# A change to a kernel

A Trainium2 kernel in Tile. Each change is traced through the code before it is run; then its result is given, and at the end why.

## The inputs

The reference program's inputs, by name, type and shape:

~~~text
x: float32 [8, 256, 128]
ctx_1024: float32 [8, 256, 128]
g_xattn: float32 [4]
g_ffn: float32 [4]
L0_xattn_Wq: float32 [128, 128]
L0_xattn_bq: float32 [128]
L0_xattn_Wk: float32 [128, 128]
L0_xattn_bk: float32 [128]
L0_xattn_Wv: float32 [128, 128]
L0_xattn_bv: float32 [128]
L0_xattn_Wo: float32 [128, 128]
L0_xattn_bo: float32 [128]
L0_ffn_w_router: float32 [128]
L0_ffn_w_block: float32 [128, 128]
L1_xattn_Wv: float32 [128, 128]
L1_xattn_Wk: float32 [128, 128]
L1_xattn_Wq: float32 [128, 128]
L1_xattn_Wo: float32 [128, 128]
L1_xattn_bo: float32 [128]
L1_ffn_w_router: float32 [128, 8]
L1_ffn_fc1_w: float32 [8, 128, 256]
L1_ffn_fc2_w: float32 [8, 128, 128]
L1_ffn_gate_w: float32 [128, 256]
L1_ffn_up_w: float32 [128, 256]
L1_ffn_down_w: float32 [256, 128]
L2_xattn_Wq: float32 [128, 128]
L2_xattn_bq: float32 [128]
L2_xattn_Wk: float32 [128, 128]
L2_xattn_bk: float32 [128]
L2_xattn_Wv: float32 [128, 128]
L2_xattn_bv: float32 [128]
L2_xattn_Wo: float32 [128, 128]
L2_xattn_bo: float32 [128]
L2_ffn_gate_w: float32 [128, 8]
L2_ffn_gate_b: float32 [8]
L2_ffn_w1: float32 [8, 128, 512]
L2_ffn_b1: float32 [8, 512]
L2_ffn_w2: float32 [8, 512, 128]
L2_ffn_b2: float32 [8, 128]
L2_ffn_ws1: float32 [128, 512]
L2_ffn_bs1: float32 [512]
L2_ffn_ws2: float32 [512, 128]
L2_ffn_bs2: float32 [128]
L3_xattn_Wq: float32 [128, 128]
L3_xattn_bq: float32 [128]
L3_xattn_Wk: float32 [128, 128]
L3_xattn_bk: float32 [128]
L3_xattn_Wv: float32 [128, 128]
L3_xattn_bv: float32 [128]
L3_xattn_Wo: float32 [128, 128]
L3_xattn_bo: float32 [128]
L3_ffn_weight: float32 [128, 128]
L3_ffn_bias: float32 [128]
~~~

## The kernel

This version passes the check below. Parts that the changes do not touch are left out, as marked.

~~~python
from contextlib import ExitStack
import concourse.bass as bass
import concourse.tile as tile
from concourse import mybir
from concourse.masks import make_identity
from concourse._compat import with_exitstack
F32 = mybir.dt.float32
I32 = mybir.dt.int32
U32 = mybir.dt.uint32
AF = mybir.ActivationFunctionType
ALU = mybir.AluOpType
AX = mybir.AxisListType
PSUM = bass.MemoryType.PSUM
P = 128
NB = 8
S = 256
D = 128
NT = NB * S // P
H = 16
HD = 8
NL = 4
NG = 2
SCALE = 1.0 / HD**0.5
NEG = -1.0e30
LN_EPS = 1e-5
TOP_TOKENS = 192
TOP_QUERIES = 51
NE = 8
HID = 512
NCH = HID // P
ROW = D + 2
CAP = NB * S
TILES = (2 * NB * S + NE * (P - 1)) // P
SENT = NE * CAP + TILES * P
@with_exitstack
def tile_gated_cross_attention_stack(ctx: ExitStack, tc: tile.TileContext, ins: dict, out: bass.AP):
    nc = tc.nc
    const = ctx.enter_context(tc.tile_pool(name="const", bufs=1))
    big = ctx.enter_context(tc.tile_pool(name="big", bufs=2))
    work = ctx.enter_context(tc.tile_pool(name="work", bufs=6))
    small = ctx.enter_context(tc.tile_pool(name="small", bufs=3))
    heads = ctx.enter_context(tc.tile_pool(name="heads", bufs=4))
    moe = ctx.enter_context(tc.tile_pool(name="moe", bufs=4))
    dram = ctx.enter_context(tc.tile_pool(name="dram", bufs=1, space=bass.MemoryType.DRAM))
    ps1 = ctx.enter_context(tc.tile_pool(name="ps1", bufs=8, space=PSUM))
    def one_bank():
        return ps1.tile([P, 512], F32, tag="one", name="one")
    def work4(name, n):
        return work.tile([P, 1024], F32, tag="work4", name=name)[:, 0:n]
    def work1(name, n=256):
        return work.tile([P, 256], F32, tag="work1", name=name)[:, 0:n]
    def load(name, shape, eng=nc.sync):
        t = const.tile(shape, F32, tag=name, name=name)
        eng.dma_start(out=t, in_=ins[name])
        return t
    xs = const.tile([P, NT, D], F32, tag="xs", name="xs")
    x_tiles = ins["x"].rearrange("(t p) d -> p t d", p=P)
    for i in range(4):
        nc.sync.dma_start(out=xs[:, 4 * i : 4 * i + 4, :], in_=x_tiles[:, 4 * i : 4 * i + 4, :])
    wqk = big.tile([P, NL, 2, D], F32, tag="big", name="wqk")
    nc.scalar.dma_start(out=wqk, in_=ins["wqk"])
    ctxT = load("ctxT", [P, NB * S])
    bqk = const.tile([P, NL, 2, NG], F32, tag="bqk", name="bqk")
    nc.vector.memset(bqk, 0.0)
    for h in range(8):
        at = 32 * (h // 2) + 16 * (h % 2)
        nc.scalar.dma_start(
            out=bqk[at : at + HD], in_=ins["bqk"][32 * (h % 4) : 32 * (h % 4) + HD, :, :, h // 4 :: 2]
        )
    gates = const.tile([P, 2 * NL], F32, tag="gates", name="gates")
    nc.scalar.dma_start(out=gates, in_=ins["gates"].to_broadcast([P, 2 * NL]))
    wvo = load("wvo", [P, NL, 2, D])
    arows = big.tile([P, NL * 2, D], F32, tag="big", name="arows")
    nc.sync.dma_start(out=arows, in_=ins["rows"][:, 0 : 2 * NL, :].to_broadcast([P, NL * 2, D]))
    rows = const.tile([P, 4, D], F32, tag="rows", name="rows")
    nc.sync.dma_start(out=rows, in_=ins["rows"][:, 2 * NL :, :].to_broadcast([P, 4, D]))
    bv3 = const.tile([P, D], F32, tag="bv3", name="bv3")
    nc.sync.dma_start(out=bv3, in_=ins["rows"][:, 2 * NL - 2, :].to_broadcast([P, D]))
    bv = const.tile([P, NL], F32, tag="bv", name="bv")
    for l in range(NL):
        nc.sync.dma_start(out=bv[:, l : l + 1], in_=ins["rows"][0, 2 * l, :].unsqueeze(1))
    wr0 = load("wr0", [P, 1])
    wb0 = load("wb0", [P, D])
# ... lines 84 to 90 left out
    w1 = const.tile([P, 1, HID], F32, tag="w1", name="w1")
    nc.sync.dma_start(out=w1, in_=ins["w1"][:, NE:, :])
    b1 = load("b1", [P, NE + 1, NCH])
    w2 = const.tile([P, 1, NCH, D], F32, tag="w2", name="w2")
    nc.sync.dma_start(out=w2, in_=ins["w2"][:, NE:, :, :])
    b2 = load("b2", [NE, D])
    w3 = load("w3", [P, D])
    wqk3 = const.tile([P, 2, D], F32, tag="wqk3", name="wqk3")
    nc.sync.dma_start(out=wqk3, in_=ins["wqk"][:, NL - 1, :, :])
    ident = const.tile([P, P], F32, tag="ident", name="ident")
    make_identity(nc, ident)
    wqp = []
    for l in range(NL):
        t = const.tile([P, 2, H, 16], F32, tag=f"wqp{l}", name=f"wqp{l}")
        nc.gpsimd.memset(t, 0.0)
        for i in range(2):
            nc.gpsimd.tensor_copy(t[:, i, :, 0:HD], wqk[:, l, i, :].rearrange("p (h d) -> p h d", d=HD))
        wqp.append(t.rearrange("p i (g j) c -> p i g (j c)", g=NG))
    half = const.tile([P, 2], F32, tag="half", name="half")
    last = const.tile([P, 1], F32, tag="last", name="last")
    pick = const.tile([P, 2, 4], F32, tag="pick", name="pick")
    nc.gpsimd.memset(pick, 1.0)
    nc.gpsimd.affine_select(
        pick, pick, pattern=[[-16, 2], [-32, 4]], compare_op=ALU.is_ge, fill=0.0, base=0, channel_multiplier=1
    )
    nc.gpsimd.affine_select(
        pick, pick, pattern=[[16, 2], [32, 4]], compare_op=ALU.is_ge, fill=0.0, base=15, channel_multiplier=-1
    )
    nc.vector.tensor_reduce(half, pick, AX.X, ALU.max)
    pick = const.tile([P, 4], F32, tag="pick1", name="pick1")
    nc.gpsimd.memset(pick, 0.0)
    nc.gpsimd.affine_select(
        pick, pick, pattern=[[-32, 4]], compare_op=ALU.not_equal, fill=1.0, base=-31, channel_multiplier=1
    )
    nc.vector.tensor_reduce(last, pick, AX.X, ALU.max)
    bk = const.tile([P, NL, NG], F32, tag="bk", name="bk")
    nc.vector.tensor_scalar(bk, bqk[:, :, 1, :], last, None, ALU.add)
    bq = const.tile([P, 2, NL, NG], F32, tag="bq", name="bq")
    for s in range(2):
        nc.vector.tensor_scalar(bq[:, s], bqk[:, :, 0, :], half[:, s : s + 1], None, ALU.mult)
    ones = const.tile([P, 256], F32, tag="ones", name="ones")
    nc.gpsimd.memset(ones, 1.0)
    mean_w = const.tile([P, P], F32, tag="mean_w", name="mean_w")
    nc.gpsimd.memset(mean_w, 1.0 / S)
    eps = const.tile([P, 1], F32, tag="eps", name="eps")
    nc.gpsimd.memset(eps, LN_EPS)
    mask_q = const.tile([P, 256], F32, tag="mask_q", name="mask_q")
    nc.gpsimd.memset(mask_q, 0.0)
    d = mask_q[:, 128:256]
    nc.gpsimd.affine_select(d, d, pattern=[[-1, P]], compare_op=ALU.is_ge, fill=NEG, base=0, channel_multiplier=1)
    before = const.tile([P, 2, 256], F32, tag="before", name="before")
    nc.gpsimd.memset(before, 1.0)
    nc.gpsimd.affine_select(
        before, before, pattern=[[P, 2], [-1, 256]], compare_op=ALU.is_gt, fill=0.0, base=0, channel_multiplier=1
    )
    order = const.tile([P, NE], F32, tag="order", name="order")
    nc.gpsimd.iota(
        order, pattern=[[-1, NE]], base=NE, channel_multiplier=0, allow_small_or_imprecise_dtypes=True
    )
    prior = const.tile([P, P], F32, tag="prior", name="prior")
    nc.gpsimd.memset(prior, 1.0)
    nc.gpsimd.affine_select(
        prior, prior, pattern=[[1, P]], compare_op=ALU.is_gt, fill=0.0, base=0, channel_multiplier=-1
    )
    keep = const.tile([P, P], F32, tag="keep", name="keep")
    nc.gpsimd.memset(keep, 1.0)
    nc.gpsimd.memset(keep.rearrange("p (e t) -> p e t", t=NT)[:, :, 0], 0.0)
    def count(name, n, step, base=0, lanes=0):
        t = const.tile([P, n], F32, tag=name, name=name)
        nc.gpsimd.iota(
            t, pattern=[[step, n]], base=base, channel_multiplier=lanes, allow_small_or_imprecise_dtypes=True
        )
        return t
    region = count("region", NE, CAP)
    first = count("first", NE, 1)
    tiles = count("tiles", TILES, 1)
    lane = count("lane", 1, 1, 0, 1)
    token2 = count("token2", NT, 2 * P, 0, 2)
    sent = dram.tile([SENT, ROW], F32, tag="sent", name="sent")
    done = dram.tile([2 * NB * S + P, D], F32, tag="done", name="done")
    empty = const.tile([P, ROW], F32, tag="empty", name="empty")
    nc.gpsimd.memset(empty, -1.0)
    nc.gpsimd.iota(
        empty[:, D + 1 :], pattern=[[1, 1]], base=2 * NB * S, channel_multiplier=1, allow_small_or_imprecise_dtypes=True
    )
    nc.scalar.dma_start(
        out=sent.rearrange("(n p) c -> p n c", p=P), in_=empty.unsqueeze(1).to_broadcast([P, SENT // P, ROW])
    )
    wr0_all = const.tile([P, P], F32, tag="wr0_all", name="wr0_all")
    nc.gpsimd.tensor_copy(wr0_all, wr0.to_broadcast([P, P]))
    vaug = []
    for i in range(2):
        t = const.tile([P, 2, H, 32], F32, tag=f"vaug{i}", name=f"vaug{i}")
        nc.gpsimd.memset(t, 0.0)
        nc.gpsimd.memset(t[:, :, :, HD], 1.0)
        vaug.append(t)
    tg = const.tile([P, 2 * NL], F32, tag="tg", name="tg")
    nc.scalar.activation(tg, gates, AF.Tanh)
    ob = const.tile([P, NL, D], F32, tag="ob", name="ob")
    for l in range(NL):
        o = ob[:, l, :]
        if l < NL - 1:
            bv_all = work1("bv_all", P)
            nc.gpsimd.tensor_copy(bv_all, bv[:, l : l + 1].to_broadcast([P, P]))
            ps = one_bank()
            nc.tensor.matmul(ps[:, 0:D], lhsT=bv_all, rhs=wvo[:, l, 1, :], start=True, stop=True)
            nc.vector.tensor_tensor(o, ps[:, 0:D], arows[:, 2 * l + 1, :], ALU.add)
            nc.vector.tensor_scalar(o, o, tg[:, l : l + 1], None, ALU.mult)
        else:
            nc.vector.tensor_scalar(o, arows[:, 2 * l + 1, :], tg[:, l : l + 1], None, ALU.mult)
    one_row = ones[0:1, 0:P]
    xn = const.tile([P, NT, D], F32, tag="xn", name="xn")
    xnT = const.tile([P, NB * S], F32, tag="xnT", name="xnT")
    def row(i):
        return rows[0:1, i - 2 * NL, :]
    def layernorm(xn=xn):
        for blk in range(4):
            st = small.tile([P, 4, 6], F32, tag="st", name="st")
            mv = small.tile([P, 4, 2], F32, tag="mv", name="mv")
# ... lines 210 to 212 left out
            rs = small.tile([P, 4], F32, tag="rs", name="rs")
# ... lines 214 to 224 left out
    def attention(l, causal=False, chosen=None):
        qs, ks, es, nms, us, cos, pts = {}, {}, {}, {}, {}, {}, {}
        def strip(j):
            return slice(32 * j, 32 * j + 32)
        def add_bias(b):
            xb = xs[:, 2 * b : 2 * b + 2, :]
            nc.gpsimd.tensor_tensor(xb, xb, ob[:, l, :].unsqueeze(1).to_broadcast([P, 2, D]), ALU.add)
        def keys(m, g):
            ps = one_bank()
            nc.tensor.matmul(ps, lhsT=wqp[l][:, 1, g, :], rhs=ctxT[:, m * 512 : (m + 1) * 512], start=True, stop=True)
            t = heads.tile([P, 2, S], F32, tag="kT", name="kT")
            nc.scalar.activation(t.rearrange("p b k -> p (b k)"), ps, AF.Identity, bias=bk[:, l, g : g + 1])
            ks[m, g] = t
        def queries(m, g):
            ps = one_bank()
            nc.tensor.matmul(ps, lhsT=wqp[l][:, 0, g, :], rhs=xnT[:, m * 512 : (m + 1) * 512], start=True, stop=True)
            t = heads.tile([P, 2, 2, S], F32, tag="qT", name="qT")
            ps = ps.rearrange("p (b q) -> p b q", b=2)
            nc.scalar.activation(
                t[:, :, 0, :], ps, AF.Identity, bias=bq[:, 0, l, g : g + 1], scale=half[:, 0:1]
            )
            nc.vector.tensor_scalar(t[:, :, 1, :], ps, half[:, 1:2], bq[:, 1, l, g : g + 1], ALU.mult, ALU.add)
            qs[m, g] = t
        def vals(b):
            ps = one_bank()
            for c in range(2):
                nc.tensor.matmul(
                    ps[:, c * P : (c + 1) * P], lhsT=ctxT[:, b * S + c * P : b * S + (c + 1) * P],
                    rhs=wvo[:, l, 0, :], start=True, stop=True,
                )
            o = vaug[b % 2][:, :, :, 0:HD]
            ps = ps[:, 0:S].rearrange("p (c h d) -> p c h d", c=2, d=HD)
            if chosen is None:
                nc.scalar.copy(o, ps)
            else:
                for c in range(2):
                    nc.vector.tensor_tensor(o[:, c], ps[:, c], bv3.rearrange("p (h d) -> p h d", d=HD), ALU.add)
        def units(mb, wb, t):
            g, c, jp = t // 4, (t // 2) % 2, t % 2
            todo, after = [], []
            if mb is not None:
                if t % 4 == 0:
                    nms[mb, g] = small.tile([P, 4, 2, 2], F32, tag="nm", name="nm")
                q, k, nm = qs[mb // 2, g], ks[mb // 2, g], nms[mb, g]
                w = P if causal and c == 0 else S
                for j in (2 * jp, 2 * jp + 1):
                    ps = one_bank()
# ... lines 272 to 276 left out
            if wb is not None:
                if t % 4 == 0:
                    es[wb, g] = big.tile([P, 2, 4, 2, S], F32, tag="big", name="e")
                q, k, e = qs[wb // 2, g], ks[wb // 2, g], es[wb, g]
                w = P if causal and c == 1 else S
                jw = 1 - jp if mb is not None else jp
                for j in (2 * jw, 2 * jw + 1):
                    ps = one_bank()
# ... lines 285 to 295 left out
            if wb is not None and causal and t % 2 == 1:
                d = es[wb, g][:, c, :, :, 0:P].rearrange("p j s q -> p (j s) q")
                nc.gpsimd.affine_select(
                    d, d, pattern=[[0, 8], [1, P]], compare_op=ALU.is_ge, fill=0.0, base=0, channel_multiplier=-1
                )
        def maxima(ps, nm, j, c, w):
            if not causal:
                nc.vector.tensor_reduce(
                    nm[:, j, :, c], ps.rearrange("p (s k) -> p s k", s=2), AX.X, ALU.max, negate=True
                )
                return
            for s in range(2):
                junk = work1("junk")
                nc.vector.tensor_tensor_reduce(
                    out=junk[:, 0:w], in0=ps[:, s * w : (s + 1) * w], in1=mask_q[:, S - w : S], scale=1.0, scalar=NEG,
                    op0=ALU.add, op1=ALU.max, accum_out=nm[:, j, s, c : c + 1],
                )
        def weights(ps, e, j, c, w):
            o = e[:, c, j, :, 0:w]
            nc.scalar.activation(o, ps[:, 0 : 2 * w].rearrange("p (s q) -> p s q", s=2), AF.Exp, scale=SCALE)
        def lower(b, g):
            ps = one_bank()
            nm = nms.pop((b, g)).rearrange("p j s c -> p (j s c)")
            nc.tensor.matmul(ps[0:16, 0:P], lhsT=nm, rhs=ident, start=True, stop=True)
            t = small.tile([16, P], F32, tag="nT", name="nT")
            nc.vector.tensor_scalar(t, ps[0:16, 0:P], -1.0 if causal else 1.0, None, ALU.mult)
            q = qs[b // 2, g]
            nc.sync.dma_start(out=q[31::32, b % 2, :, :].rearrange("p s q -> p (s q)"), in_=t)
        def values(b, g):
            e = es.pop((b, g))
            ps = one_bank()
            for c in range(2):
                q0 = P if causal and c == 1 else 0
                for s in range(2):
                    for j in range(4):
                        at = (8 * g + 2 * j + s) * 32 - 16 * s
                        va = vaug[b % 2][:, c].rearrange("p h e -> p (h e)")
                        nc.tensor.matmul(
                            ps[strip(j), q0:S], lhsT=va[:, at : at + 32], rhs=e[:, c, j, s, 0 : S - q0],
                            start=c == 0 and s == 0, stop=c == 1 and s == 1,
                        )
            if g == 0:
                us[b] = work4("u", 512).rearrange("p (g q) -> p g q", g=2)
            nc.scalar.copy(us[b][:, g, :], ps[:, 0:S])
        def turn(b):
            u = us.pop(b)
            pt = one_bank()
            for c in range(2):
# ... lines 344 to 347 left out
            rd = small.tile([P, 2, H], F32, tag="rd", name="rd")
# ... lines 349 to 351 left out
            co = work1("co").rearrange("p (c h d) -> p c h d", c=2, h=H)
            nc.vector.tensor_tensor(co, pt[:, :, :, 0:HD], rd.unsqueeze(3).to_broadcast([P, 2, H, HD]), ALU.mult)
            cos[b] = co
        def back(b):
            co = cos.pop(b)
            pt = one_bank()
            for c in range(2):
                nc.tensor.transpose(pt[:, c * P : (c + 1) * P], co[:, c, :, :].rearrange("p h d -> p (h d)"), ident)
            cT = work1("cT")
            nc.scalar.copy(cT, pt[:, 0:S])
            pts[b] = cT
        def output(b):
            cT = pts.pop(b)
            px = one_bank()
            for c in range(2):
                nc.tensor.matmul(
                    px[:, c * P : (c + 1) * P], lhsT=cT[:, c * P : (c + 1) * P], rhs=wvo[:, l, 1, :], start=True, stop=True
                )
            xb = xs[:, 2 * b : 2 * b + 2, :].rearrange("p t d -> p (t d)")
            nc.vector.scalar_tensor_tensor(xb, px[:, 0:S], tg[:, l : l + 1], xb, ALU.mult, ALU.add)
        with tc.manual_schedule():
# ... lines 373 to 380 left out
            for b in range(NB + 1):
                m, more = b // 2, b + 1 < NB
                for t in range(8):
                    if b < NB:
                        units(b + 1 if more else None, b, t)
                    if t == 1:
                        if b < NB:
                            lower(b, 1)
                            add_bias(b)
                        if b:
                            values(b - 1, 1)
                    elif t == 3:
                        if b:
                            turn(b - 1)
                        if m < 3:
                            if b % 2 == 0:
                                keys(m + 1, 0)
                            else:
                                keys(m + 1, 1)
                                queries(m + 1, 1)
                    elif t == 5:
                        if b:
                            back(b - 1)
                        if more:
                            lower(b + 1, 0)
                        if b < NB:
                            values(b, 0)
                    elif t == 7:
                        if b:
                            output(b - 1)
                        if m < 3 and b % 2 == 0:
                            queries(m + 1, 0)
                        if more:
                            vals(b + 1)
    def ffn0():
        cnt = small.tile([P, 2, NT], F32, tag="cnt", name="cnt")
        for b in range(NB):
            ps = one_bank()
            nc.tensor.matmul(ps[:, 0:S], lhsT=wr0_all, rhs=xnT[:, b * S : (b + 1) * S], start=True, stop=True)
            sc = work1("sc")
            nc.scalar.copy(sc, ps[:, 0:S])
            for c in range(2):
                t = 2 * b + c
                own = small.tile([P, 1], F32, tag="own", name="own")
# ... lines 425 to 433 left out
                nc.vector.scalar_tensor_tensor(
                    junk, sc, own, before[:, c, :], ALU.is_equal, ALU.mult, accum_out=cnt[:, 1, t : t + 1]
                )
        rank = small.tile([P, NT], F32, tag="rank", name="rank")
        nc.vector.tensor_add(rank, cnt[:, 0, :], cnt[:, 1, :])
        g = tg[:, NL : NL + 1]
        ga = small.tile([P, NT], F32, tag="ga", name="ga")
        gb = small.tile([P, NT], F32, tag="gb", name="gb")
        nc.vector.tensor_scalar(ga, rank, float(TOP_TOKENS), g, ALU.is_lt, ALU.mult)
        nc.vector.tensor_scalar(gb, rank, float(TOP_TOKENS), g, ALU.is_ge, ALU.mult)
        for blk in range(4):
            ps = one_bank()
            for i in range(4):
                t = 4 * blk + i
                nc.tensor.matmul(
                    ps[:, i * P : (i + 1) * P], lhsT=xnT[:, t * P : (t + 1) * P], rhs=wb0, start=True, stop=True
                )
            act = work4("act0", 512).rearrange("p (t d) -> p t d", t=4)
            nc.scalar.activation(act.rearrange("p t d -> p (t d)"), ps, AF.Gelu_apprx_tanh)
            for i in range(4):
                t = 4 * blk + i
                xt = xs[:, t, :]
                nc.vector.scalar_tensor_tensor(xt, act[:, i, :], ga[:, t : t + 1], xt, ALU.mult, ALU.add)
                nc.vector.scalar_tensor_tensor(xt, xn[:, t, :], gb[:, t : t + 1], xt, ALU.mult, ALU.add)
    def route(w, bias):
        ps = one_bank()
        for t in range(NT):
            o = ps[:, t * NE : (t + 1) * NE]
            nc.tensor.matmul(o, lhsT=xnT[:, t * P : (t + 1) * P], rhs=w, start=True, stop=bias is None)
            if bias is not None:
                nc.tensor.matmul(o, lhsT=one_row, rhs=bias, start=False, stop=True)
        shape = [P, NT, NE]
        def new(name, s=shape):
            return small.tile(s, F32, tag=name, name=name, bufs=1)
        lg = new("lg")
        nc.vector.tensor_copy(lg.rearrange("p t e -> p (t e)"), ps[:, 0 : NT * NE])
        def best(src, n):
            m = new(f"m{n}", [P, NT])
            oh = new(f"oh{n}")
            mx = new(f"mx{n}", [P, NT])
            nc.vector.tensor_reduce(m, src, AX.X, ALU.max)
            nc.vector.tensor_tensor(oh, src, m.unsqueeze(2).to_broadcast(shape), ALU.is_equal)
            nc.vector.tensor_tensor(oh, oh, order.unsqueeze(1).to_broadcast(shape), ALU.mult)
            nc.vector.tensor_reduce(mx, oh, AX.X, ALU.max)
            nc.vector.tensor_tensor(oh, oh, mx.unsqueeze(2).to_broadcast(shape), ALU.is_equal)
            return m, oh
        m1, oh1 = best(lg, 1)
# ... lines 481 to 490 left out
    def ffn1():
# ... lines 492 to 494 left out
        nc.vector.tensor_scalar_mul(s2, s2, g)
        nc.vector.tensor_tensor(cg, cg, s1.unsqueeze(2).to_broadcast([P, NT, NE]), ALU.mult)
        nc.vector.tensor_tensor(cg2, cg2, s2.unsqueeze(2).to_broadcast([P, NT, NE]), ALU.mult)
        nc.vector.tensor_add(cg, cg, cg2)
        def hidden(blk, wa, wb):
            pa, pb = one_bank(), one_bank()
            toks = xnT[:, blk * 512 : (blk + 1) * 512]
            nc.tensor.matmul(pa, lhsT=wa, rhs=toks, start=True, stop=True)
            nc.tensor.matmul(pb, lhsT=wb, rhs=toks, start=True, stop=True)
            act = work4("act1", 512)
            nc.scalar.activation(act, pa, AF.Silu)
            nc.vector.tensor_tensor(act, act, pb, ALU.mult)
            return act
        def project(blk, acts, ws, scalar):
            py = one_bank()
            for i in range(4):
                for n, (a, w) in enumerate(zip(acts, ws)):
                    nc.tensor.matmul(
                        py[:, i * P : (i + 1) * P], lhsT=a[:, i * P : (i + 1) * P], rhs=w,
                        start=n == 0, stop=n == len(ws) - 1,
                    )
            for i in range(4):
                t = 4 * blk + i
                nc.vector.scalar_tensor_tensor(
                    xs[:, t, :], py[:, i * P : (i + 1) * P], scalar(t), xs[:, t, :], ALU.mult, ALU.add
                )
        pending = None
        for blk in range(4):
            for e in range(NE + 1):
                if e < NE:
                    acts = [hidden(blk, fc1[:, e, 0:D], fc1[:, e, D : 2 * D])]
                    job = (blk, acts, [fc2[:, e, :]], lambda t, e=e: cg[:, t, e : e + 1])
                else:
                    acts = [hidden(blk, gu1[:, 0, c * P : (c + 1) * P], gu1[:, 1, c * P : (c + 1) * P]) for c in range(2)]
                    job = (blk, acts, [dn1[:, 0, :], dn1[:, 1, :]], lambda t: g)
                if pending:
                    project(*pending)
                pending = job
        project(*pending)
    def ffn2():
        g = tg[:, NL + 2 : NL + 3]
        xr = big.tile([P, NT, ROW], F32, tag="big", name="xr")
        layernorm(xr[:, :, 0:D])
        oh1, oh2, s1, s2 = route(gw2, gb2)
        shape = [P, NT, NE]
        def new(name, s):
            return small.tile(s, F32, tag=name, name=name, bufs=1)
        mask, cmb, tmp = new("mask", shape), new("cmb", shape), new("tmp", shape)
        nc.vector.tensor_add(mask, oh1, oh2)
        flat = mask.rearrange("p t e -> p (t e)")
        ps = one_bank()
        nc.tensor.matmul(ps[:, 0:P], lhsT=prior, rhs=flat, start=True, stop=True)
        nc.tensor.matmul(ps[:, P : 2 * P], lhsT=ones[:, 0:P], rhs=flat, start=True, stop=True)
        tot, inc = new("tot", [P, NE, NT]), new("inc", [P, NE, NT])
        nc.vector.tensor_copy(tot, ps[:, P : 2 * P].rearrange("p (t e) -> p e t", e=NE))
        nc.vector.tensor_tensor_scan(
            inc.rearrange("p e t -> p (e t)"), keep, tot.rearrange("p e t -> p (e t)"), 0.0, ALU.mult, ALU.add
        )
        cnt = new("cnt2", [P, NE])
        nc.vector.tensor_copy(cnt, inc[:, :, NT - 1])
        nc.vector.tensor_sub(inc, inc, tot)
        nc.vector.tensor_tensor(inc, inc, region.unsqueeze(2).to_broadcast([P, NE, NT]), ALU.add)
        nc.vector.tensor_tensor(
            tmp, ps[:, 0:P].rearrange("p (t e) -> p t e", e=NE), inc.rearrange("p e t -> p t e"), ALU.add
        )
        rows2 = []
        for k, oh in ((0, oh1), (1, oh2)):
            nc.vector.tensor_tensor(mask, oh, tmp, ALU.mult)
            r = new(f"rows{k}", [P, NT])
            nc.vector.tensor_reduce(r, mask, AX.X, ALU.add)
            ri = small.tile([P, NT], U32, tag=f"rowi{k}", name=f"rowi{k}", bufs=1)
            nc.vector.tensor_copy(ri, r)
            rows2.append(ri)
        nc.vector.tensor_copy(xr[:, :, D], r)
        nc.vector.tensor_copy(xr[:, :, D + 1], token2)
        for t in range(NT):
            for k in range(2):
                nc.gpsimd.indirect_dma_start(
                    out=sent[:, :], out_offset=bass.IndirectOffsetOnAxis(ap=rows2[k][:, t : t + 1], axis=0),
                    in_=xr[:, t, :], in_offset=None,
                )
        ti = small.tile([P, NE], I32, tag="ti", name="ti", bufs=1)
        nc.vector.tensor_scalar_add(cnt, cnt, float(P - 1))
        nc.vector.tensor_copy(ti, cnt)
        nc.vector.tensor_single_scalar(ti, ti, 7, ALU.arith_shift_right)
        nc.vector.tensor_copy(cnt, ti)
        upto = new("upto", [P, NE])
        nc.vector.tensor_tensor_scan(upto, ones[:, 0:NE], cnt, 0.0, ALU.mult, ALU.add)
        past = new("past", [P, TILES, NE])
        ub = upto.unsqueeze(1).to_broadcast([P, TILES, NE])
        nc.vector.tensor_tensor(past, ub, tiles.unsqueeze(2).to_broadcast([P, TILES, NE]), ALU.is_le)
        te, tr = new("te", [P, TILES]), new("tr", [P, TILES])
        nc.vector.tensor_reduce(te, past, AX.X, ALU.add)
        nc.vector.tensor_tensor(past, past, ub, ALU.mult)
        nc.vector.tensor_reduce(tr, past, AX.X, ALU.max)
        nc.vector.tensor_sub(tr, tiles, tr)
        nc.vector.tensor_scalar(tr, tr, float(P), None, ALU.mult)
        nc.vector.scalar_tensor_tensor(tr, te, float(CAP), tr, ALU.mult, ALU.add)
        table = small.tile([P, 2, TILES], I32, tag="table", name="table", bufs=1)
        nc.vector.tensor_copy(table[:, 0, :], te)
        nc.vector.tensor_copy(table[:, 1, :], tr)
        nc.vector.tensor_scalar(tr, tr, lane, None, ALU.add)
        tb = new("tb", [P, TILES, NCH])
        past = past.rearrange("p i e -> p (i e)").rearrange("p (i e) -> p i e", e=NE)
        nc.vector.tensor_tensor(
            past, te.unsqueeze(2).to_broadcast([P, TILES, NE]), first.unsqueeze(1).to_broadcast([P, TILES, NE]), ALU.is_equal
        )
        for c in range(NCH):
            pick = new("pickb", [P, TILES, NE])
            nc.vector.tensor_tensor(
                pick, past, b1[:, 0:NE, c].unsqueeze(1).to_broadcast([P, TILES, NE]), ALU.mult
            )
            nc.vector.tensor_reduce(tb[:, :, c], pick, AX.X, ALU.add)
        nc.vector.tensor_tensor(cmb, oh1, s1.unsqueeze(2).to_broadcast(shape), ALU.mult)
        nc.vector.tensor_tensor(tmp, oh2, s2.unsqueeze(2).to_broadcast(shape), ALU.mult)
        nc.vector.tensor_add(cmb, cmb, tmp)
        cmbT = xn[0:NE, :, :].rearrange("p t d -> p (t d)")
        for blk in range(4):
            ps = one_bank()
            for i in range(4):
                nc.tensor.matmul(
                    ps[0:NE, i * P : (i + 1) * P], lhsT=cmb[:, 4 * blk + i, :], rhs=ident, start=True, stop=True
                )
            nc.scalar.copy(cmbT[:, blk * 512 : (blk + 1) * 512], ps[0:NE, :])
        nc.vector.tensor_scalar_mul(s1, s1, g)
        nc.vector.tensor_scalar_mul(s2, s2, g)
        def shared_hidden(blk):
            hT = [heads.tile([P, 2, 512], F32, tag="qT", name="hT") for _ in range(2)]
            for ch in range(NCH):
                ps = one_bank()
                nc.tensor.matmul(
                    ps, lhsT=w1[:, 0, ch * P : (ch + 1) * P], rhs=xnT[:, blk * 512 : (blk + 1) * 512], start=True, stop=True
                )
                nc.scalar.activation(hT[ch // 2][:, ch % 2, :], ps, AF.Gelu, bias=b1[:, NE, ch : ch + 1])
            return hT
        def shared_project(blk, hT):
            py = one_bank()
            for i in range(4):
                t = 4 * blk + i
                o = py[:, i * P : (i + 1) * P]
                for ch in range(NCH):
                    nc.tensor.matmul(
                        o, lhsT=hT[ch // 2][:, ch % 2, i * P : (i + 1) * P], rhs=w2[:, 0, ch, :], start=ch == 0, stop=False
                    )
                nc.tensor.matmul(o, lhsT=cmbT[:, t * P : (t + 1) * P], rhs=b2, start=False, stop=False)
                nc.tensor.matmul(o, lhsT=one_row, rhs=row(2 * NL + 2), start=False, stop=True)
            xb = xs[:, 4 * blk : 4 * blk + 4, :].rearrange("p t d -> p (t d)")
            nc.vector.scalar_tensor_tensor(xb, py, g, xb, ALU.mult, ALU.add)
        loaded, turned, acts = {}, {}, {}
        def fetch(i):
            e = nc.sync.value_load(table[0:1, 0, i : i + 1], min_val=0, max_val=NE)
            r = nc.sync.value_load(table[0:1, 1, i : i + 1], min_val=0, max_val=SENT - P)
            xt = moe.tile([P, ROW], F32, tag="xt", name="xt")
            wa = heads.tile([P, HID], F32, tag="kT", name="wa")
            wb = moe.tile([P, NCH, D], F32, tag="wb", name="wb")
            nc.sync.dma_start(out=xt, in_=sent[bass.ds(r, P), :])
            nc.sync.dma_start(out=wa, in_=ins["w1"][:, bass.ds(e, 1), :].rearrange("p e h -> p (e h)"))
            nc.sync.dma_start(
                out=wb.rearrange("p c d -> p (c d)"), in_=ins["w2"][:, bass.ds(e, 1), :, :].rearrange("p e c d -> p (e c d)")
            )
            loaded[i] = xt, wa, wb
        def turn(i):
            xt = loaded[i][0]
            ps = one_bank()
            nc.tensor.transpose(ps[:, 0:P], xt[:, 0:D], ident)
            xT = moe.tile([P, P], F32, tag="xT", name="xT")
            nc.vector.tensor_copy(xT, ps[:, 0:P])
            ids = moe.tile([P, 1], U32, tag="ids", name="ids")
            nc.vector.tensor_scalar(ids, xt[:, D : D + 1], tr[:, i : i + 1], xt[:, D + 1 : D + 2], ALU.is_equal, ALU.add)
            turned[i] = xT, ids
        def hidden(i):
            wa = loaded[i][1]
            ps = one_bank()
            for ch in range(NCH):
                nc.tensor.matmul(
                    ps[:, ch * P : (ch + 1) * P], lhsT=wa[:, ch * P : (ch + 1) * P], rhs=turned[i][0], start=True, stop=True
                )
            h = work4("h", HID).rearrange("p (c t) -> p c t", c=NCH)
            for ch in range(NCH):
                nc.scalar.activation(h[:, ch, :], ps[:, ch * P : (ch + 1) * P], AF.Gelu, bias=tb[:, i, ch : ch + 1])
            acts[i] = h
        def project(i):
            h, wb = acts.pop(i), loaded.pop(i)[2]
            ids = turned.pop(i)[1]
            ps = one_bank()
            for ch in range(NCH):
                nc.tensor.matmul(ps[:, 0:D], lhsT=h[:, ch, :], rhs=wb[:, ch, :], start=ch == 0, stop=ch == NCH - 1)
            y = moe.tile([P, D], F32, tag="y", name="y")
            nc.vector.tensor_copy(y, ps[:, 0:D])
            nc.gpsimd.indirect_dma_start(
                out=done[:, :], out_offset=bass.IndirectOffsetOnAxis(ap=ids, axis=0), in_=y, in_offset=None
            )
        with tc.manual_schedule():
            for i in range(4):
                fetch(i)
            hT = shared_hidden(0)
            for blk in range(1, 3):
                more = shared_hidden(blk)
                shared_project(blk - 1, hT)
                hT = more
            shared_project(2, hT)
            for i in range(TILES + 2):
                if i < TILES:
                    if i >= 4:
                        fetch(i)
                    turn(i)
                if 0 <= i - 1 < TILES:
                    hidden(i - 1)
                if 0 <= i - 2 < TILES:
                    project(i - 2)
            shared_project(3, shared_hidden(3))
            for blk in range(4):
                yt = big.tile([P, 4, 2, D], F32, tag="big", name="yt")
                nc.sync.dma_start(
                    out=yt, in_=done[blk * 1024 : (blk + 1) * 1024, :].rearrange("(t p k) d -> p t k d", t=4, k=2)
                )
                for i in range(4):
                    t = 4 * blk + i
                    xt = xs[:, t, :]
                    for k, s in ((0, s1), (1, s2)):
                        nc.vector.scalar_tensor_tensor(xt, yt[:, i, k, :], s[:, t : t + 1], xt, ALU.mult, ALU.add)
    def choose():
        qk = big.tile([P, NB, 4, D], F32, tag="big", name="qk")
        n2 = work4("n2", NB * 4 * H).rearrange("p (b n) -> p b n", b=NB)
        for b in range(NB):
            ps = one_bank()
            for i, src in ((0, xnT), (1, ctxT)):
                for c in range(2):
                    o = ps[:, (2 * i + c) * P : (2 * i + c + 1) * P]
                    nc.tensor.matmul(
                        o, lhsT=src[:, b * S + c * P : b * S + (c + 1) * P], rhs=wqk3[:, i, :], start=True, stop=False
                    )
                    nc.tensor.matmul(o, lhsT=one_row, rhs=row(2 * NL + i), start=False, stop=True)
            v = qk[:, b, :, :].rearrange("p c d -> p (c d)")
            nc.scalar.copy(v, ps)
# ... lines 730 to 736 left out
        sc, left, gt, eq, pre = (a.rearrange("p t d -> p (t d)") for a in (sc, left, gt, eq, pre))
        for b in range(NB):
            v = qk[:, b, :, :].rearrange("p c (h d) -> p (c h) d", d=HD)
            nc.vector.tensor_tensor(v, v, n2[:, b, :].unsqueeze(2).to_broadcast([P, 4 * H, HD]), ALU.mult)
            ps = one_bank()
            for c in range(2):
                nc.tensor.matmul(ps[:, 0:D], lhsT=mean_w, rhs=qk[:, b, 2 + c, :], start=c == 0, stop=c == 1)
            pr = work1("pr").rearrange("p (c d) -> p c d", c=2)
            nc.vector.tensor_tensor(
                pr, qk[:, b, 0:2, :], ps[:, 0:D].unsqueeze(1).to_broadcast([P, 2, D]), ALU.mult
            )
            nc.vector.tensor_reduce(
# ... lines 749 to 753 left out
        top = small.tile([P, 8], F32, tag="top", name="top", bufs=1)
        cnt = small.tile([P, 1], F32, tag="over", name="over", bufs=1)
# ... lines 756 to 764 left out
        nc.vector.tensor_scalar(gt, sc, least, None, ALU.is_gt, ALU.add, accum_out=cnt)
        nc.vector.tensor_scalar(cnt, cnt, -1.0, float(TOP_QUERIES), ALU.mult, ALU.add)
        nc.vector.tensor_scalar(eq, sc, least, None, ALU.is_equal)
        nc.vector.tensor_tensor_scan(pre, ones, eq, 0.0, ALU.mult, ALU.add)
        nc.vector.scalar_tensor_tensor(eq, pre, cnt, eq, ALU.is_le, ALU.mult)
# ... lines 770 to 775 left out
    def to_grid(src, n):
        nb = 4 * n
        k8 = 1.5 * 2.0**20
        def new(name):
            return work4(name, n * D)
        blocks = src.rearrange("p t (k e) -> p (t k) e", e=32)
        def wide(a):
            return a.unsqueeze(2).to_broadcast([P, nb, 32])
        def cut(a):
            return a.rearrange("p (n e) -> p n e", e=32)
        scl = small.tile([P, 16], F32, tag="q_scl", name="q_scl")[:, 0:nb]
        inv = small.tile([P, 16], F32, tag="q_inv", name="q_inv")[:, 0:nb]
        nc.vector.tensor_reduce(scl, blocks, AX.X, ALU.max, apply_absolute_value=True)
        nc.vector.tensor_scalar(scl, scl, 1.0 / 7.5, 1e-30, ALU.mult, ALU.max)
        nc.vector.reciprocal(inv, scl)
        y, m, t, r = new("q_y"), new("q_m"), new("q_t"), new("q_r")
        nc.vector.tensor_tensor(cut(y), blocks, wide(inv), ALU.mult)
        nc.vector.tensor_scalar(y, y, -7.5, 7.5, ALU.max, ALU.min)
        nc.vector.tensor_single_scalar(r.bitcast(I32), y.bitcast(I32), 0x7FFFFFFF, ALU.bitwise_and)
        nc.vector.tensor_scalar(m, r, 2.0, 1.0, ALU.is_ge, ALU.add)
        nc.vector.tensor_scalar(t, r, 4.0, 2.0, ALU.is_ge, ALU.mult)
# ... lines 797 to 805 left out
    def grid_weight():
        r = to_grid(w3.unsqueeze(1), 1)
        ps = one_bank()
        nc.tensor.transpose(ps[:, 0:P], r, ident)
        t = const.tile([P, D], F32, tag="w3T", name="w3T")
        nc.scalar.copy(t, ps[:, 0:P])
        return t
# ... lines 813 to 815 left out
        for blk in range(4):
# ... lines 817 to 852 left out
    def strips(v, ninth):
        t = np.zeros((4, 4, 32), f)
        t[:, :, 0:8] = v.reshape(4, 4, 8)
        t[:, :, 8] = ninth
        return t.reshape(4, 128).T
    layers = range(4)
    def bias(l, n):
        return a.get(f"L{l}_xattn_b{n}", zero)
    def wT(l, n):
        return a[f"L{l}_xattn_W{n}"].T
    def rows_first(w):
        return w.transpose(1, 0, 2)
# ... lines 865 to 890 left out
def kernel(**inputs):
# ... lines 892 to 897 left out
    arrays, ins = {}, {}
    for name, a in _lay_out({k: _np.asarray(v) for k, v in inputs.items()}).items():
        a = _np.ascontiguousarray(a)
        arrays[f"in_{name}_dram"] = a
        ins[name] = nc.dram_tensor(f"in_{name}_dram", a.shape, _mybir.dt.from_np(a.dtype), kind="ExternalInput").ap()
    out = nc.dram_tensor("out_0_dram", (2048, 128), _mybir.dt.float32, kind="ExternalOutput").ap()
# ... lines 904 to 908 left out
~~~

## The check

Each version is built for the chip and then run in the instruction-level simulator with its race detector on. The run must end, and the outputs must be finite and agree with the reference within bounds. A version can fail by a data race, a semaphore race, a deadlock, NaN or inf, wrong values, a read of memory that it has not written, or a refusal by the build. The simulator fills memory that was never written with NaN and refuses most reads of bytes that still belong to an earlier tile. Tile gives a tile its slot at its first write; tiles of one tag take their slots in the order in which the code first writes them, while other ready work may be reordered; a deadlock over slots is found when the kernel is built.

## Change 1, to the kernel above

~~~diff
--- before.py
+++ after.py
@@ -173,9 +173,14 @@
     nc.gpsimd.iota(
         empty[:, D + 1 :], pattern=[[1, 1]], base=2 * NB * S, channel_multiplier=1, allow_small_or_imprecise_dtypes=True
     )
-    nc.scalar.dma_start(
-        out=sent.rearrange("(n p) c -> p n c", p=P), in_=empty.unsqueeze(1).to_broadcast([P, SENT // P, ROW])
-    )
+    def clear(i):
+        a, b = i * CAP, min((i + 1) * CAP, SENT) if i < NE else SENT
+        for lo in range(a, b, CAP):
+            hi = min(lo + CAP, b)
+            nc.gpsimd.dma_start(
+                out=sent[lo:hi, :].rearrange("(n p) c -> p n c", p=P),
+                in_=empty.unsqueeze(1).to_broadcast([P, (hi - lo) // P, ROW]),
+            )
     wr0_all = const.tile([P, P], F32, tag="wr0_all", name="wr0_all")
     nc.gpsimd.tensor_copy(wr0_all, wr0.to_broadcast([P, P]))
     vaug = []
@@ -406,6 +411,8 @@
                         if b < NB:
                             values(b, 0)
                     elif t == 7:
+                        if l == 0:
+                            clear(b)
                         if b:
                             output(b - 1)
                         if m < 3 and b % 2 == 0:
@@ -539,6 +546,12 @@
         shape = [P, NT, NE]
         def new(name, s):
             return small.tile(s, F32, tag=name, name=name, bufs=1)
+        def scatter(group, dst, rows, src):
+            i = nc.gpsimd.indirect_dma_start(
+                out=dst[:, :], out_offset=bass.IndirectOffsetOnAxis(ap=rows, axis=0), in_=src, in_offset=None
+            )
+            tc.declare_no_dep(i.ins, group=group, reason="no two of a group write the same row")
+            tc.add_to_no_dep_group(group, i.ins)
         mask, cmb, tmp = new("mask", shape), new("cmb", shape), new("tmp", shape)
         nc.vector.tensor_add(mask, oh1, oh2)
         flat = mask.rearrange("p t e -> p (t e)")
@@ -569,10 +582,7 @@
         nc.vector.tensor_copy(xr[:, :, D + 1], token2)
         for t in range(NT):
             for k in range(2):
-                nc.gpsimd.indirect_dma_start(
-                    out=sent[:, :], out_offset=bass.IndirectOffsetOnAxis(ap=rows2[k][:, t : t + 1], axis=0),
-                    in_=xr[:, t, :], in_offset=None,
-                )
+                scatter("sent", sent, rows2[k][:, t : t + 1], xr[:, t, :])
         ti = small.tile([P, NE], I32, tag="ti", name="ti", bufs=1)
         nc.vector.tensor_scalar_add(cnt, cnt, float(P - 1))
         nc.vector.tensor_copy(ti, cnt)
@@ -590,9 +600,9 @@
         nc.vector.tensor_sub(tr, tiles, tr)
         nc.vector.tensor_scalar(tr, tr, float(P), None, ALU.mult)
         nc.vector.scalar_tensor_tensor(tr, te, float(CAP), tr, ALU.mult, ALU.add)
-        table = small.tile([P, 2, TILES], I32, tag="table", name="table", bufs=1)
-        nc.vector.tensor_copy(table[:, 0, :], te)
-        nc.vector.tensor_copy(table[:, 1, :], tr)
+        table = small.tile([P, TILES + 1, 2], I32, tag="table", name="table", bufs=1)
+        nc.vector.tensor_copy(table[:, 0:TILES, 0], te)
+        nc.vector.tensor_copy(table[:, 0:TILES, 1], tr)
         nc.vector.tensor_scalar(tr, tr, lane, None, ALU.add)
         tb = new("tb", [P, TILES, NCH])
         past = past.rearrange("p i e -> p (i e)").rearrange("p (i e) -> p i e", e=NE)
@@ -641,9 +651,19 @@
             xb = xs[:, 4 * blk : 4 * blk + 4, :].rearrange("p t d -> p (t d)")
             nc.vector.scalar_tensor_tensor(xb, py, g, xb, ALU.mult, ALU.add)
         loaded, turned, acts = {}, {}, {}
+        places = {}
         def fetch(i):
-            e = nc.sync.value_load(table[0:1, 0, i : i + 1], min_val=0, max_val=NE)
-            r = nc.sync.value_load(table[0:1, 1, i : i + 1], min_val=0, max_val=SENT - P)
+            if i % 4 == 0:
+                n = min(4, TILES - i)
+                _, v = nc.values_load_multi_w_load_instructions(
+                    table[0:1, i : i + n, :].rearrange("p i k -> p (i k)"), engines=[mybir.EngineType.SP],
+                    min_val=0, max_val=SENT - P,
+                    skip_runtime_bounds_check_because="experts and rows come from counts that add up to the rows sent",
+                )
+                for k in range(n):
+                    places[i + k] = v[2 * k], v[2 * k + 1]
+            e, r = places.pop(i)
+            e = nc.s_assert_within(e, 0, NE, skip_runtime_bounds_check_because="it counts the experts before a tile")
             xt = moe.tile([P, ROW], F32, tag="xt", name="xt")
             wa = heads.tile([P, HID], F32, tag="kT", name="wa")
             wb = moe.tile([P, NCH, D], F32, tag="wb", name="wb")
@@ -681,18 +701,15 @@
                 nc.tensor.matmul(ps[:, 0:D], lhsT=h[:, ch, :], rhs=wb[:, ch, :], start=ch == 0, stop=ch == NCH - 1)
             y = moe.tile([P, D], F32, tag="y", name="y")
             nc.vector.tensor_copy(y, ps[:, 0:D])
-            nc.gpsimd.indirect_dma_start(
-                out=done[:, :], out_offset=bass.IndirectOffsetOnAxis(ap=ids, axis=0), in_=y, in_offset=None
-            )
-        with tc.manual_schedule():
+            scatter("done", done, ids, y)
+        e = mybir.EngineType
+        with tc.manual_schedule(engines={e.PE, e.Activation, e.DVE, e.SP}):
             for i in range(4):
                 fetch(i)
             hT = shared_hidden(0)
-            for blk in range(1, 3):
-                more = shared_hidden(blk)
-                shared_project(blk - 1, hT)
-                hT = more
-            shared_project(2, hT)
+            more = shared_hidden(1)
+            shared_project(0, hT)
+            shared_project(1, more)
             for i in range(TILES + 2):
                 if i < TILES:
                     if i >= 4:
@@ -702,7 +719,10 @@
                     hidden(i - 1)
                 if 0 <= i - 2 < TILES:
                     project(i - 2)
-            shared_project(3, shared_hidden(3))
+                if i in (10, 26):
+                    hT = shared_hidden(2 if i == 10 else 3)
+                if i in (11, 27):
+                    shared_project(2 if i == 11 else 3, hT)
             for blk in range(4):
                 yt = big.tile([P, 4, 2, D], F32, tag="big", name="yt")
                 nc.sync.dma_start(
~~~

### Trace

1. The diff, in order.
 - The single `nc.scalar.dma_start` that fills `sent` becomes `clear(i)`, which uses `nc.gpsimd.dma_start` on DRAM rows of `sent`.
 - `attention` calls `clear(b)` at `t == 7` when `l == 0`.
 - `scatter` wraps the indirect DMA with `declare_no_dep` and `add_to_no_dep_group`.
 - The 32 writes into `sent` use group "sent".
 - `table` changes from `[P, 2, TILES]` to `[P, TILES + 1, 2]`.
 - `fetch` loads up to eight values at a time into `places`.
 - `project` scatters into `done` under group "done".
 - `manual_schedule` names PE, Activation, DVE and SP only.
 - The shared blocks move to before the loop and to i = 10, 11, 26 and 27.

2. Sizes. `TILES` = (4096 + 1016) // 128 = 39. `SENT` = 16384 + 4992 = 21376, or 167 groups of 128 rows.

3. Does `clear` cover all of `sent`?
 - The loop `for b in range(NB + 1)` gives b = 0..8, each reaching t = 7.
 - b = 0 writes rows 0..2047, b = 3 writes 6144..8191 and b = 7 writes 14336..16383.
 - b = 8 takes a = 16384, b = 21376 in pieces 16384..18431, 18432..20479 and 20480..21375; the last is 896 rows, n = 7.
 - Every start is a multiple of 128, so row n*128 + p still receives `empty[p]`. Coverage is complete provided `attention` is called with l = 0; the call is in lines left out.

4. Is the source ready, and is the issuer legal? `empty` is written by `memset` and `iota` on gpsimd before `clear` is defined, and the DMA read is a tracked dependency. A DRAM destination with an SBUF source is an ordinary DMA, with no cast and no transpose. Each piece has at most 2048 rows of 520 bytes, which the Pool queue can take in turn.

5. Can a scatter into `sent` overtake a clear? The clears are not members of group "sent", so the dependency on them remains. Different scatters of the group touch different rows: `inc` holds the expert's region plus its running total, `prior` gives the rank within a tile of tokens, and `oh1` and `oh2` select different experts. A (token, expert) pair therefore has its own row, and the group's stated reason is true for "sent". The fetch of `xt` is not in the group and keeps its dependencies on the scatters.

6. `table` and the loads.
 - `table[:, 0:TILES, 0]` and `[..., 1]` are written by two DVE copies. Entry 39 is never written.
 - i = 0: n = 4, entries 0..3, eight values, `places[k] = v[2k], v[2k+1]`, which is expert then row.
 - i = 20: entries 20..23. i = 36: n = min(4, 3) = 3, entries 36..38, six values, so entry 39 is outside the slice.
 - e lies in 0..8, and `ins["w1"]` has index 8, since `w1` loads `[:, NE:, :]`. The largest row for te = 8 is 16384 plus at most 38*128, within `SENT - P` = 21248.
 - Size goes from 312 to 320 bytes per partition; space is not a concern.

7. Could slots lock up?
 - `kT` has four slots, filled by fetch 0..3. fetch(4) needs `wa` of tile 0, whose last reader `hidden(0)` stands at i = 1.
 - `xt` and `wb` of tile i-4 end at `project(i-4)`, at iteration i-2, before fetch(i).
 - `qT` has four slots: `shared_hidden(0)` and `shared_hidden(1)` take all, and projects 0 and 1 release them. At i = 10 two are taken, released at 11; 26 and 27 repeat that.
 - PSUM tag "one" has eight bufs, and no step holds more than a few banks. Each allocation is preceded in code order by its releasers, so no cycle appears.

8. Is the name `e = mybir.EngineType` harmful? `fetch` assigns its own `e`, and no closure of `ffn2` reads the outer one. `hT` is set at 10 before 11, and at 26 before 27. Blocks 0..3 are each projected once, and the `yt` sums follow. `cmbT` in `xn` is not rewritten meanwhile.

9. Is the reason also true for group "done"?
 - `ids` is `is_equal(xt[:, D], tr) + xt[:, D + 1]`. A real row gives 2*token or 2*token + 1, unique over all tiles.
 - A padding row holds -1 in column D, which equals no row number, and `2*NB*S + p` in column D + 1. Its destination is 4096 + p.
 - That value depends on the lane alone, not on the tile, so two tiles that both have lane p empty write the same row of `done`.

10. Do such tiles occur close together?
 - The last tile of an expert has its upper lanes empty unless its count is a multiple of 128.
 - The 4096 rows fill 32 tiles' worth, and eight partial tails typically bring the used tiles to about 36 of 39.
 - The rest have te = 8 and rows from 16384 up, all `empty`. With 36 used, tiles 36, 37 and 38 each write all of rows 4096..4223, and tile 35 writes part of them.

11. Does something else order those writes?
 - Scatter i reads `y` and `ids`, tags of four bufs in `moe`, so the copy into `y` of tile i+4 waits for scatter i. That orders i and i+4.
 - Tiles 36, 37 and 38 are one and two apart, inside the four slots, and no later tile takes a slot of theirs, so no slot wait orders them.
 - Both are issued from Pool, but the Trainium skill (DMA: Bandwidth & Descriptors) states that two DMAs through the same engine are not ordered, and nothing orders DMAs across the 16 engines; only the completion semaphore does. `declare_no_dep` removes that wait, which the former direct call had.

12. Does the collision change output? The final loads read `done[blk * 1024 : (blk + 1) * 1024]`, rows 0..4095 only. The overlapping rows are never read, so values stay right and finite. What remains is a write-write pair on DRAM that nothing orders. Whether the detector resolves indirect addresses, or honours the declared group, the printed lines do not show.

13. Weighing. Clearing, table, slots and the moved shared blocks close. The one fault is in `scatter("done", done, ids, y)`: the padding lanes make its reason false, and neighbouring unused tiles write the same 128 rows unordered. The forecast is a data race on `done`, with substantial doubt, because the rows are a dump area and the detector may accept the declaration.

Verdict before the run: it fails with a data race (chance of passing: 48 in 100).

### Result

The version failed with a data race.

~~~text
RaceCondition: Single-core race (core 0)
WRITE(done_214) without proper synchronization with prior op WRITE(done_214) that updates DMASW7_49 to 160, but this WRITE only waited on DMASW7_49 >= 144. Both are SDMA packets (numbered per (queue, engine) ring, over the whole run, in the order their producers registered them): prior is packet #79 on SWDGE queue 0 (qPoolDynamic) engine 0; current is packet #80 on SWDGE queue 0 (qPoolDynamic) engine 0: same ring (engine 0), but no packet from #79 up to (not including) #80 carries DMB or WB, and a bit on the later packet itself orders nothing before it. Remedy: DMB or WB on the earlier packet  [cut]
Prior Instruction I-9000 :  PL DMACopy wait:S[DVE_49]>=1464 out=[dt.float32@done_214_set:[[128, 4224], [1, 128]]] in=[dt.float32@y_8996_set:[[128, 128], [1, 128]], dt.uint32@ids_8915_set:[[1, 128], [1, 1]], R[Pool_last_index_8998]] queue=qPoolDynamic mode=Copy oob_is_err=True cce_op=AluOpType.bypass single_packet=False ant_dge_precooked=False  update:S[DMASW7_49]+=16
Current Instruction I-9020 :  PL DMACopy wait:S[DVE_49]>=1465 out=[dt.float32@done_214_set:[[128, 4224], [1, 128]]] in=[dt.float32@y_9016_set:[[128, 128], [1, 128]], dt.uint32@ids_8947_set:[[1, 128], [1, 1]], R[Pool_last_index_9018]] queue=qPoolDynamic mode=Copy oob_is_err=True cce_op=AluOpType.bypass single_packet=False ant_dge_precooked=False  update:S[DMASW0_49]+=16
~~~

## Trying a fix

Steps 9 to 11 found this fault. I-9000 and I-9020 are neighbouring `scatter("done", ...)` calls: the prior write takes `DMASW7_49` to 160, while the current one waited only for 144. Giving padding lanes rows of their own per tile makes the group's reason true and keeps the group.

~~~diff
--- before.py
+++ after.py
@@ -168,5 +168,5 @@
     token2 = count("token2", NT, 2 * P, 0, 2)
     sent = dram.tile([SENT, ROW], F32, tag="sent", name="sent")
-    done = dram.tile([2 * NB * S + P, D], F32, tag="done", name="done")
+    done = dram.tile([2 * NB * S + TILES * P, D], F32, tag="done", name="done")
     empty = const.tile([P, ROW], F32, tag="empty", name="empty")
     nc.gpsimd.memset(empty, -1.0)
@@ -681,5 +681,8 @@
             nc.vector.tensor_copy(xT, ps[:, 0:P])
             ids = moe.tile([P, 1], U32, tag="ids", name="ids")
-            nc.vector.tensor_scalar(ids, xt[:, D : D + 1], tr[:, i : i + 1], xt[:, D + 1 : D + 2], ALU.is_equal, ALU.add)
+            pad = small.tile([P, 1], F32, tag="own", name="pad")
+            nc.vector.tensor_scalar(pad, xt[:, D : D + 1], 0.0, float(i * P), ALU.is_lt, ALU.mult)
+            nc.vector.tensor_scalar(pad, pad, xt[:, D + 1 : D + 2], None, ALU.add)
+            nc.vector.tensor_scalar(ids, xt[:, D : D + 1], tr[:, i : i + 1], pad, ALU.is_equal, ALU.add)
             turned[i] = xT, ids
         def hidden(i):
~~~

Only padding has a negative column D, so lane p of tile i goes to 4096 + 128*i + p. The largest is 9087, inside the 9088 rows, and exact in fp32. Real rows keep their destinations, so no two scatters meet. `pad` reuses the slots of tag "own" and adds no SBUF. The risk left is a later fault that the stop hid, such as the `yt` loads waiting on too few group members; the `xt` fetches passed that pattern. Chance of passing: 87 in 100.

The patched version passed the check.

The run confirms that rows distinct per tile remove the conflict while group "done" keeps its declaration; the patched version was not run on a chip. The patch cures the fault and adds no wait between scatters. It keeps every part of the change, at the price of a larger `done` and two more DVE instructions per tile. The message names no tile. Its waits for the DVE counts 1464 and 1465 leave no `turn` between the two copies into `y`, which points to tiles 36 and 37 or 37 and 38 (inferred).

## Why change 1 failed

Within one ring a write is not ordered after an earlier write, and nothing is ordered across engines; the Trainium skill (DMA: Bandwidth & Descriptors) asks for a wait on the first DMA's completion semaphore. Before the change, the undeclared `indirect_dma_start` kept Tile's dependency, which supplied that wait. On a chip the outputs should not change, since the final loads read rows 0 to 4095, never the overlapped ones (not run).

The trace in hindsight. The forecast of a data race was right. Steps 9 to 11 decided it and hold. Step 7 is inexact about `xt`: its last readers are in `turn(i-4)`, and of the two tiles `project(i-4)` reads only `wb`, so the slot of `xt` is free even earlier. The count of about 36 used tiles in step 10 is an estimate that depends on the routing. Step 3 rested on the unprinted call of `attention` with l = 0. Step 12's doubt is settled: the detector does not accept the declaration as an order, and it resolves indirect rows, since the patched version keeps the declaration and, for the order of these scatters, differs only in which rows they write.

To carry over. When a change declares indirect writes free of dependencies because their rows differ, compute the destination of padding and unused entries as well as real ones, across every pair that neither slot reuse nor another wait orders.
